# A change to a kernel

A Trainium2 kernel in Tile. Each change is traced through the code before it is run; then its result is given, and at the end why.

## The inputs

From the reference program:

~~~python
kernel_name = 'mk_cond_seq_d4_seqx_r4_2796f5'
~~~

The reference program's inputs, by name, type and shape:

~~~text
x: float32 [4, 512, 288]
cond_1152: float32 [4, 288]
L0_cond_w_adaln: float32 [288, 1728]
L0_cond_b_adaln: float32 [1728]
L0_cond_w_qkv: float32 [288, 864]
L0_cond_b_qkv: float32 [864]
L0_cond_w_proj: float32 [288, 288]
L0_cond_b_proj: float32 [288]
L0_cond_w_gate: float32 [288, 4]
L0_cond_w1: float32 [4, 288, 1152]
L0_cond_b1: float32 [4, 1152]
L0_cond_w2: float32 [4, 1152, 288]
L0_cond_b2: float32 [4, 288]
L1_cond_W_qkv: float32 [288, 864]
L1_cond_b_qkv: float32 [864]
L1_cond_W_proj: float32 [288, 288]
L1_cond_b_proj: float32 [288]
L1_cond_W_fc1: float32 [288, 1152]
L1_cond_b_fc1: float32 [1152]
L1_cond_W_fc2: float32 [1152, 288]
L1_cond_b_fc2: float32 [288]
L1_cond_W_ada: float32 [288, 1728]
L1_cond_b_ada: float32 [1728]
L2_cond_qkv_w: float32 [288, 864]
L2_cond_qkv_b: float32 [864]
L2_cond_proj_w: float32 [288, 288]
L2_cond_proj_b: float32 [288]
L2_cond_fc1_w: float32 [288, 1152]
L2_cond_fc1_b: float32 [1152]
L2_cond_fc2_w: float32 [1152, 288]
L2_cond_fc2_b: float32 [288]
L2_cond_ada_w: float32 [288, 1728]
L2_cond_ada_b: float32 [1728]
L3_cond_qkv_w: float32 [288, 864]
L3_cond_qkv_b: float32 [864]
L3_cond_out_w: float32 [288, 288]
L3_cond_out_b: float32 [288]
L3_cond_w1: float32 [288, 1152]
L3_cond_b1: float32 [1152]
L3_cond_w2: float32 [1152, 288]
L3_cond_b2: float32 [288]
L3_cond_ada_w: float32 [288, 1728]
L3_cond_ada_b: float32 [1728]
~~~

## The kernel

This version passes the check below. Parts that the changes do not touch are left out, as marked.

~~~python
from contextlib import ExitStack
import numpy as np
import concourse.bass as bass
import concourse.tile as tile
from concourse import mybir
from concourse._compat import with_exitstack
from concourse.masks import make_identity
F32 = mybir.dt.float32
AF = mybir.ActivationFunctionType
ALU = mybir.AluOpType
AX = mybir.AxisListType
B, S, C = 4, 512, 288
NH, HD = 16, 18
NE = 4
FF = 4 * C
P = 128
KP = 96
NK = C // KP
HP = 32
HG = P // HP
NG = NH // HG
NT = B * S // P
TB = S // P
NF = FF // P
NL = 4
EPS = 1e-6
ONE = HD
SCALE = HD**-0.5
OVER_HEADS = 2
KF = 2
RC = C - KF * P
NR = 3
CX = KF * P + NR * RC
HO = HD + 1
UQ = 2 * HG * HO
NQ = NG * UQ
NQB = -(-NQ // P)
LEAD = 6
N_UNITS = B * NG
N_STEPS = N_UNITS * TB
ATT_GAPS = 2 * (LEAD + N_STEPS + 1)
MLP_GAPS = 2 * NF
BT = 2 * P
N_BLOCKS = 2 * B * S // BT + NE - 1
INSIDE = (44, 56)
RATE = 1.6
SLACK = 8
EARLY = 4
TRIOS = [[0, 1, 2], [3, 4, 5], [6, 7, 8]]
DUOS = [[0, 1], [2, 3], [4, 5], [6, 7], [8]]
@with_exitstack
def tile_dit_blocks(ctx: ExitStack, tc: tile.TileContext, x_in, cond_t, sel_den, sel_b, w_gate, layers, out):
    nc = tc.nc
    const = ctx.enter_context(tc.tile_pool(name="const", bufs=1))
    wpool = ctx.enter_context(tc.tile_pool(name="wpool", bufs=1))
    work = ctx.enter_context(tc.tile_pool(name="work", bufs=2))
    small = ctx.enter_context(tc.tile_pool(name="small", bufs=2))
    psum = ctx.enter_context(tc.tile_pool(name="psum", bufs=1, space=bass.MemoryType.PSUM))
    dram = ctx.enter_context(tc.tile_pool(name="dram", bufs=2, space=bass.MemoryType.DRAM))
    ctx.enter_context(tc.manual_schedule())
    banks = psum.tile([P, 8, 512], F32, name="banks")
    n_layers = len(layers)
    flow = {"now": 0, "turn": 0, "others": (6, 7), "credit": 0.0, "rate": 0.0}
    chain, beside = [], []
    ready = {}
    products, lanes, loads, spreads, casts, moves = [], [], [], [], [], []
    open_product, open_lane, open_load, open_spread, open_cast, open_move = [], [], [], [], [], []
    WAIT = "wait"
    class Whole(float):
        pass
    BANK = "bank"
    def mark(key, delay=1):
        ready[key] = flow["now"] + delay
    def other():
        flow["turn"] += 1
        free = flow["others"]
        return banks[:, free[flow["turn"] % len(free)], :]
    def task(where, due, reads, gen):
        where.append((due, reads, gen))
        where.sort(key=lambda item: item[0])
    def take(where, late_only, slack=0):
        for i, (due, reads, gen) in enumerate(where):
            if late_only and due + slack > flow["now"]:
                return None
            if all(ready.get(key, 1 << 30) <= flow["now"] for key in reads):
                return where.pop(i)
        return None
    def fill(where, started, us, slack=0):
        while True:
            if not started:
                item = take(where, us <= 0, slack)
                if item is None:
                    return us
                started.append(item)
            if us <= 0 and started[0][0] + slack > flow["now"]:
                return us
            try:
# ... lines 98 to 104 left out
    def fill_others():
        fill(lanes, open_lane, 1.0, SLACK)
        fill(moves, open_move, 1.0, SLACK)
        fill(loads, open_load, 1000.0)
        fill(spreads, open_spread, 1000.0)
        fill(casts, open_cast, 1000.0)
    def gap(us):
        flow["now"] += 1
        before = flow["turn"]
        wanted = any(item[1] for item in chain + beside)
        fill(products, open_product, 0.0 if wanted else us)
        used = flow["turn"] != before or bool(open_product)
        fill_others()
        if chain or beside:
            close_all()
            follow(used)
    def whole_products(us):
        flow["now"] += 1
        fill_others()
        flow["now"] += 1
        done = 0.0
        while True:
            if not open_product:
                item = take(products, done > us)
                if item is None:
                    break
                open_product.append(item)
            elif done > us and open_product[0][0] > flow["now"]:
                break
            took = close()
# ... lines 135 to 139 left out
    def follow(used):
        flow["credit"] = min(flow["credit"] + flow["rate"], 3.0)
        bank = [not used]
        def piece(item):
            if item[1]:
                if not bank[0]:
                    return False
                bank[0] = item[1] = False
            cost = next(item[0], None)
            if cost is None:
                (chain if item in chain else beside).remove(item)
                return False
            if cost is BANK:
                item[1] = True
                return piece(item)
            if cost is WAIT:
                return False
            flow["credit"] -= cost
            return True
        for item in beside + chain:
            if item[1]:
                piece(item)
        for item in list(beside):
            if not item[1]:
                go_on = piece(item)
                while go_on and flow["credit"] > 0:
                    go_on = piece(item)
        for item in list(chain):
            while flow["credit"] > 0 and piece(item):
                pass
    def rebase(start):
        for key in ready:
            ready[key] += start - flow["now"]
        flow["now"] = start
    def close():
        us = 0.0
# ... lines 176 to 186 left out
    def close_all():
        while open_product:
            if next(open_product[0][2], None) is None:
                open_product.pop()
    silu_c = const.tile([P, KF + 1, B], F32, name="silu_c")
    nc.sync.dma_start(silu_c[:, :KF, :], cond_t[: KF * P, :].rearrange("(k p) b -> p k b", p=P))
    nc.sync.dma_start(silu_c[:RC, KF, :], cond_t[KF * P :, :])
    x = const.tile([P, NT, C], F32, name="x")
    wg = const.tile([P, KF + 1, NE], F32, name="wg")
    ident = const.tile([P, P], F32, name="ident")
    make_identity(nc, ident)
    ones = const.tile([P, P], F32, name="ones")
    nc.gpsimd.memset(ones, 1.0)
    minus_half = const.tile([P, TB], F32, name="minus_half")
    nc.gpsimd.memset(minus_half, -0.5)
    mxs = [const.tile([P, TB, HG], F32, name=f"mx{i}") for i in range(2)]
    spreads_of = [const.tile([P, 2, S], F32, name=f"qk{i}") for i in range(4)]
    def clear():
        for t in spreads_of:
            nc.gpsimd.memset(t, 0.0)
        mark("cleared")
        yield 0.5
# ... lines 209 to 211 left out
    def load_attention(l):
        w, t = layers[l], w_att[l]
        wqk = wpool.tile([P, NK, NQ + C], F32, tag="wqk", name=f"wqk{l}")
# ... lines 215 to 218 left out
        else:
            src = w["wqk"].rearrange("(k p) s (h d) -> p k s h d", p=KP, d=HP)
            bias = w["bqk"].rearrange("(o j d) s g -> o s g j d", o=1, d=HP)
            t["wqk"] = wqk[:, :, :NQ]
            wv = t["wv"] = wqk[:, :, NQ:]
            def load_unit(g, queue):
                for s in range(2):
                    at = slice(g * UQ + s * HG * HO, g * UQ + (s + 1) * HG * HO)
                    for k in range(NK):
                        queue.dma_start(
                            wqk[:KP, k, at].rearrange("p (j d) -> p j d", d=HO),
                            src[:, k, s, g * HG : (g + 1) * HG, :HO],
                        )
                    queue.dma_start(
                        wqk[KP : KP + 1, NK - 1, at].rearrange("p (j d) -> p j d", d=HO), bias[:, s, g, :, :HO]
                    )
                mark(("loaded", l, g), 6)
            def load_values():
                nc.sync.dma_start(wv[:KP], w["wv"].rearrange("(k p) f -> p k f", p=KP))
                nc.sync.dma_start(wv[KP : KP + 1, NK - 1, :], w["bv"])
            def load_whole(n):
                whole = work.tile([P, NK * S], F32, tag="hm", bufs=4, name="whole").rearrange(
                    "p (g k s f) -> p g k s f", g=n, k=NK, s=2
                )
                rows = w["wqk"].rearrange("(k p) s (g f) -> p k s g f", p=KP, f=P)
                for g in range(n):
                    for s in range(2):
                        nc.sync.dma_start(whole[:KP, g, :, s, :], rows[:, :, s, g, :])
                        nc.sync.dma_start(
                            whole[KP : KP + 1, g, NK - 1, s, :], w["bqk"][:, s, g : g + 1].rearrange("p o -> o p")
                        )
                return whole
            t["load unit"], t["load values"], t["load whole"] = load_unit, load_values, load_whole
            if l > 0:
                for g in range(NG):
                    load_unit(g, nc.sync)
                    if g == 0:
                        load_values()
                    if l == OVER_HEADS + 1 and g < NG - 1:
                        for _ in range(5):
                            yield WAIT
        mark(("loaded", l), 6)
        yield 0.0
    def load_projection(l):
        w, t = layers[l], w_att[l]
        wp = wpool.tile([P, NG, C], F32, tag="wp", name=f"wp{l}")
        t["wp"] = wp
        if l == OVER_HEADS:
            nc.sync.dma_start(wp[:KP, :NK, :], w["wp"].rearrange("(k p) f -> p k f", p=KP))
            nc.sync.dma_start(wp[KP : KP + 1, NK - 1, :], w["bp"])
        else:
            nc.sync.dma_start(wp, w["wp"].rearrange("(g p) f -> p g f", p=P))
        mark(("projection", l), 6)
        yield 0.0
    def scale_queries(l, g):
        at = slice(g * UQ, g * UQ + HG * HO)
        for k in range(NK):
            q = w_att[l]["wqk"][: KP + (1 if k == NK - 1 else 0), k, at]
            nc.gpsimd.tensor_scalar_mul(q, q, SCALE)
        mark(("weights", l, g), 1 if l == 0 else 5)
        yield 0.2
    w_mlp = {}
    def load_rest(src, name):
        rest = wpool.tile([P, 3, P], F32, tag="w1r", bufs=2, name=f"w1r_{name}")
        rows = src.rearrange("o r (i j c) -> j r (o i) c", i=3, j=3)
        for j in range(3):
            nc.sync.dma_start(rest[j * RC : (j + 1) * RC], rows[j])
        return rest
    def load_mlp(l, e):
        w = layers[l]
        f = 3 * P
        t = w_mlp[l, e] = {"w1": [], "w2": []}
        for i in range(NF // 3):
            full = wpool.tile([P, KF, f], F32, tag="w1", bufs=4, name=f"w1_{l}_{e}_{i}")
            cols = slice(i * f, (i + 1) * f)
            nc.sync.dma_start(full, w["w1"][e, : KF * P, cols].rearrange("(k p) f -> p k f", p=P))
            if i == 0:
                rest = load_rest(w["w1"][e : e + 1, KF * P :, :], f"{l}_{e}")
            t["w1"].append((full, rest[:, i, :]))
            w2 = wpool.tile([P, 3, C], F32, tag="w2", bufs=4, name=f"w2_{l}_{e}_{i}")
            nc.sync.dma_start(w2, w["w2"][e, cols, :].rearrange("(n p) c -> p n c", p=P))
            t["w2"].append(w2)
            if i == 1:
                t["b1"] = wpool.tile([P, NF], F32, tag="b1", bufs=2, name=f"b1_{l}_{e}")
                nc.sync.dma_start(t["b1"], w["b1"][e])
                t["b2"] = wpool.tile([P, C], F32, tag="b2", bufs=1, name=f"b2_{l}_{e}")
                nc.sync.dma_start(t["b2"], w["b2"][e : e + 1, :].to_broadcast([P, C]))
            yield 0.0
    mods, gates, gate_rows, rows_of, w_mod = {}, {}, {}, {}, {}
    def load_modulation(l, half, kinds, tag):
        w = layers[l]
        for kind in kinds:
            wa = w_mod[l, half, kind] = (wpool if tag == "w2" else work).tile(
                [P, KF + 1, C], F32, tag=tag, bufs=4, name=f"wa_{l}_{half}_{kind}"
            )
            if kind == 0:
                w_mod[l, half] = wpool.tile([P, C], F32, tag="bada", bufs=2, name=f"bada_{l}_{half}")
            at = slice((3 * half + kind) * C, (3 * half + kind + 1) * C)
            nc.sync.dma_start(wa[:, :KF, :], w["wada"][: KF * P, at].rearrange("(k p) f -> p k f", p=P))
            nc.sync.dma_start(wa[:RC, KF, :], w["wada"][KF * P :, at])
# ... lines 319 to 323 left out
    def mod_product(l, half, kinds):
        bada = w_mod[l, half]
        if kinds.start == 0:
            rows_of[l, half] = small.tile([P, CX], F32, tag="row", bufs=1, name=f"row_{l}_{half}")
        row = rows_of[l, half]
        pr = other()
        for k in range(KF + 1):
            rows = slice(0, P if k < KF else RC)
            for kind in kinds:
                nc.tensor.matmul(
# ... lines 334 to 336 left out
        for kind in kinds:
            at = slice(kind * HP, kind * HP + B)
            nc.vector.tensor_tensor(row[at, :C], pr[at, :C], bada[at, :], ALU.add)
            if kind < 2 and half == 1 and l:
                nc.gpsimd.tensor_copy(
                    row[at, C:].rearrange("p (r c) -> p r c", c=RC),
# ... lines 343 to 348 left out
    def modulation(l, half, kinds=range(3)):
# ... lines 350 to 362 left out
        row = rows_of[l, half]
        mod = mods[l, half] = wpool.tile([P, 2, KF + 1, B], F32, tag=f"mod{half}", bufs=4, name=f"mod_{l}_{half}")
# ... lines 365 to 368 left out
        for kind in range(2):
            at = slice(kind * HP, kind * HP + B)
            pt = other()
            for k, (c0, n) in enumerate(parts):
# ... lines 373 to 377 left out
    def gate_product(l, half):
        mod_product(l, half, range(2, 3))
        yield 1.5
    def to_memory(row, name):
        mem = dram.tile([row.shape[0], C], F32, tag=f"row_{name}", bufs=1, name=f"row_mem_{name}")
        nc.sync.dma_start(mem, row)
        return mem
    def gating(l, half):
        gate = gates[l, half] = wpool.tile([P, B, C], F32, tag=f"gate{half}", name=f"gate_{l}_{half}")
        nc.sync.dma_start(
            gate.rearrange("p b c -> p (b c)"),
            gate_rows[l, half].rearrange("(o b) c -> o (b c)", o=1).to_broadcast([P, B * C]),
        )
        mark(("gate", l, half), 8)
        yield 0.0
    tokens_mod = {}
    def token_modulation(b):
        tokens_mod[b] = [work.tile([P, C], F32, tag="ho", bufs=2, name=f"mod_{k}_{b}") for k in range(2)]
        for kind in range(2):
            nc.sync.dma_start(tokens_mod[b][kind], tokens_mod["rows"][kind][b : b + 1, :].to_broadcast([P, C]))
        mark(("token mod", b), 8)
        yield 0.0
    xh, ht = {}, {}
    held = []
    def norm(l, half, b):
        key = (l, half, b)
        n = f"{l}_{half}_{b}"
        mv = small.tile([P, TB, 2], F32, tag="mv", name=f"mv_{n}")
        for t in range(TB):
            st = small.tile([P, 6], F32, tag="st", bufs=4, name=f"st_{n}_{t}")
# ... lines 408 to 410 left out
        rstd = small.tile([P, TB], F32, tag="rstd", name=f"rstd_{n}")
        scalar = (l, half) in ((OVER_HEADS, 0), (OVER_HEADS, 1), (OVER_HEADS + 1, 0))
        if scalar:
            off = small.tile([P, TB], F32, tag="off", name=f"off_{n}")
# ... lines 415 to 426 left out
        xh[key] = work.tile([P, TB, CX], F32, tag="xh", bufs=1, name=f"xh_{n}")
# ... lines 428 to 457 left out
    def chunks(l, half, b):
        key = (l, half, b)
        mod = mods[l, half]
        if half == 0:
            ht[key] = work.tile([P, NK, S], F32, tag="ht", bufs=2, name=f"ht_{l}_{half}_{b}")
        else:
            ht[key] = work.tile([P, NK, S], F32, tag="hm", bufs=4, name=f"ht_{l}_{half}_{b}")
# ... lines 465 to 480 left out
    def add_gated(t0, n, pp, gate, name, bias=None):
        b = t0 // TB
        upd = work.tile([P, 2, C], F32, tag="upd", bufs=2, name=f"upd_{name}")
        if bias is not None:
            nc.vector.tensor_tensor(upd[:, :n, :], pp, bias.unsqueeze(1).to_broadcast([P, n, C]), ALU.add)
            pp = upd[:, :n, :]
        nc.vector.tensor_tensor(upd[:, :n, :], pp, gate[:, b : b + 1, :].to_broadcast([P, n, C]), ALU.mult)
        nc.gpsimd.tensor_tensor(x[:, t0 : t0 + n, :], x[:, t0 : t0 + n, :], upd[:, :n, :], ALU.add)
    def heads(va):
        return va[:, :, : NH * HO].rearrange("p t (h d) -> p t h d", d=HO)
    def attention(l, start):
        w = w_att[l]
        PACE = (0.3, 1.0)
        qk, sums, done, ex, rec = {}, {}, {}, {}, {}
        SUMS = banks[:, 5, :]
# ... lines 496 to 499 left out
        def at_step(s):
            return start + 2 * (s - first_step) + 1
        def constants():
            va = work.tile([P, TB, NH * HO + HP - HO], F32, tag="va", bufs=1, name=f"va_{l}")
            vas.append(va)
            nc.gpsimd.memset(va, 0.0)
            nc.gpsimd.memset(heads(va)[:, :, :, ONE : ONE + 1], 1.0)
            mark(("va", l))
            yield 0.5
        def count(b):
            counts[b] += 1
            if counts[b] == TB + NQB + (2 if b < len(direct) // 2 else 0):
                mark(("first products", l, b))
        def product(to, st, mv, us):
            for k in range(NK):
                rows = slice(0, KP + (1 if k == NK - 1 else 0))
                nc.tensor.matmul(to, st(rows, k), mv(rows, k), start=k == 0, stop=k == NK - 1)
                if k < NK - 1:
                    yield us
        def values(b, t):
            pv = other()[:, :C]
            h = ht[l, 0, b]
            yield from product(
                pv, lambda r, k: h[r, k, t * P : (t + 1) * P], lambda r, k: w["wv"][r, k, :], 0.48
            )
            nc.vector.tensor_copy(heads(vas[0])[:, t, :, :HD], pv.rearrange("p (h d) -> p h d", d=HD))
            mark(("values", l, b, t), 0)
            count(b)
            yield 0.48
        packed = {}
        def queries_keys(b, m):
            h = ht[l, 0, b]
            n = min(P, NQ - m * P)
            pq = other()
            yield from product(
                pq[:n, :], lambda r, k: w["wqk"][r, k, m * P : m * P + n], lambda r, k: h[r, k, :], 0.86
            )
            t = packed[b, m] = work.tile([P, S], F32, tag="qc", bufs=3, name=f"qc_{l}_{b}_{m}")
            nc.scalar.copy(t[:n, :], pq[:n, :])
            mark(("packed", l, b, m), int(l + b > 0))
            count(b)
            yield 0.86
        def straight(u):
            h, t = ht[l, 0, 0], spreads_of[u]
            qk[u] = t
            for s in range(2):
# ... lines 546 to 549 left out
                if s:
                    mark(("spread", l, u), 1)
                    if u == direct[-1]:
                        warm = small.tile([P, 1], F32, tag="warm", bufs=1, name=f"warm_{l}")
# ... lines 554 to 573 left out
        def score(to, u, c, of, j):
            r = slice(j * HP, (j + 1) * HP)
            nc.tensor.matmul(to, qk[u][r, of, c * P : (c + 1) * P], qk[u][r, 1 - of, :], start=True, stop=True)
        def maxima(step, bank, runs):
            u, c = divmod(step + LEAD, TB)
            assert ("spread", l, u) in ready
            for j in range(HG):
                score(banks[:, bank + j, :], u, c, 0, j)
            j = 0
            for n in runs:
                nc.vector.tensor_reduce(mxs[u % 2][:, c, j : j + n], banks[:, bank + j : bank + j + n, :], AX.X, ALU.max)
                j += n
            if c == TB - 1:
                mark(("maxima", l, u), 0 if step >= 0 else 3)
        def ahead(step, c):
            u = (step + LEAD) // TB
            for j in range(0, HG, 2):
                pair = [other() for _ in range(2)]
                for i in range(2):
                    score(pair[i], u, c, 0, j + i)
                for i in range(2):
                    nc.vector.tensor_reduce(mxs[u % 2][:, c, j + i : j + i + 1], pair[i], AX.X, ALU.max)
                if j == HG - 2 and c == TB - 1:
                    mark(("maxima", l, u), 4)
                yield Whole(1.3)
        def weights(step, to, runs):
# ... lines 600 to 603 left out
            for i in range(2):
                ex[step, i] = work.tile([P, 2, S], F32, tag="ex", bufs=6, name=f"ex_{l}_{step}_{i}")
# ... lines 606 to 613 left out
        def set_maxima(u):
            pm = other()
            for c in range(TB):
                nc.tensor.transpose(pm[:HG, c * P : (c + 1) * P], mxs[u % 2][:, c], ident)
            t = work.tile([P, S], F32, tag="qm", bufs=1, name=f"maxima_{l}_{u}")
            nc.scalar.copy(t[:HG, :], pm[:HG, :])
            for j in range(HG):
                nc.sync.dma_start(qk[u][j * HP + ONE : j * HP + ONE + 1, 0, :], t[j : j + 1, :])
            mark(("set", l, u), 0)
            yield 0.5
        def sum_values(step, to, first, last):
# ... lines 625 to 637 left out
            if u not in done:
                done[u] = work.tile([P, S], F32, tag="ot", bufs=7, name=f"ot_{l}_{u}")
# ... lines 640 to 644 left out
        def denominators(u):
            pd = other()
            for c in range(TB):
                nc.tensor.transpose(pd[:, c * P : (c + 1) * P], done[u][:, c * P : (c + 1) * P], ident)
            r1 = small.tile([P, TB, HG, 1], F32, tag="r1", name=f"r1_{l}_{u}")
            nc.vector.reciprocal(
                r1, pd.rearrange("p (c j d) -> p c j d", c=TB, j=HG)[:, :, :, ONE : ONE + 1]
            )
            rec[u] = work.tile([P, TB, HG, HP], F32, tag="rows", bufs=1, name=f"rec_{l}_{u}")
            nc.gpsimd.tensor_copy(rec[u], r1.to_broadcast([P, TB, HG, HP]))
            mark(("reciprocals", l, u), 2)
            yield 0.5
        def normalise(u):
            pd = other()
            for c in range(TB):
                nc.tensor.transpose(
                    pd[:, c * P : (c + 1) * P], rec[u][:, c].rearrange("p j d -> p (j d)"), ident
                )
            nc.vector.tensor_tensor(done[u], pd, done[u], ALU.mult)
            mark(("outputs", l, u))
            yield 0.5
        def project(b, t):
            pp = other()[:, :C]
            for g in range(NG):
                nc.tensor.matmul(
                    pp, done[b * NG + g][:, t * P : (t + 1) * P], w["wp"][:, g, :], start=g == 0, stop=g == NG - 1
                )
                if g < NG - 1:
                    yield 0.48
            add_gated(b * TB + t, 1, pp.unsqueeze(1), gates[l, 0], f"a_{l}_{b}_{t}")
            if t == TB - 1:
                mark(("x", l, 1, b))
            yield 0.48
# ... lines 678 to 685 left out
            def sum_pair(step, to):
                sum_values(step - 1, to, True, False)
                sum_values(step, to, False, True)
# ... lines 689 to 729 left out
        def ring_of(b, m):
            m, b = (m - 3, b) if m >= 3 else (m - 3 + NQB, b - 1)
            if b < 0:
                return None
            return b * NG + min(NG - 1, ((m + 1) * P - 1) // UQ)
# ... lines 735 to 809 left out
    def attention_over_heads(l):
        w = w_att[l]
        GH = 4
        QUERIES = [banks[:, 6, :], banks[:, 5, :]]
        qkv, sc, pv, o, scratch, rt = {}, {}, {}, {}, {}, {}
        tiles = [(b, t) for b in range(B) for t in range(TB)]
# ... lines 816 to 833 left out
        def weigh(i, g):
            hs = slice(g * GH, (g + 1) * GH)
            if g == 0:
                sc[i] = work.tile([P, NH, NH], F32, tag="hs", bufs=4, name=f"hs_{l}_{i}")
            prod = work.tile([P, GH, NH, HD], F32, tag="va", bufs=1, name=f"pq_{l}_{i}_{g}")
            nc.vector.tensor_tensor(
                prod,
                QUERIES[i % 2][:, :C].rearrange("p (h d) -> p h d", d=HD)[:, hs, :].unsqueeze(2).to_broadcast([P, GH, NH, HD]),
                qkv[i][:, 0].unsqueeze(1).to_broadcast([P, GH, NH, HD]),
                ALU.mult,
            )
            nc.vector.tensor_reduce(sc[i][:, hs, :], prod, AX.X, ALU.add)
        def shift(i):
            top = small.tile([P, NH, 1], F32, tag="ht1", name=f"ht1_{l}_{i}")
            nc.vector.tensor_reduce(top, sc[i], AX.X, ALU.max)
            nc.gpsimd.tensor_tensor(sc[i], sc[i], top.to_broadcast([P, NH, NH]), ALU.subtract)
        def weighted(i, g):
            hs = slice(g * GH, (g + 1) * GH)
            prod = work.tile([P, GH, HD, NH], F32, tag="ex", bufs=6, name=f"pv_{l}_{i}_{g}")
            engine = nc.vector if i >= len(tiles) - 2 and g % 2 else nc.gpsimd
            engine.tensor_tensor(
                prod,
                sc[i][:, hs, :].unsqueeze(2).to_broadcast([P, GH, HD, NH]),
                qkv[i][:, 1].rearrange("p h d -> p d h").unsqueeze(1).to_broadcast([P, GH, HD, NH]),
                ALU.mult,
            )
            pv[i, g] = prod
        def summed(i, g):
            hs = slice(g * GH, (g + 1) * GH)
            if g == 0:
                o[i] = work.tile([P, NH, HD], F32, tag="ho", bufs=2, name=f"ho_{l}_{i}")
            nc.vector.tensor_reduce(o[i][:, hs, :], pv.pop((i, g)), AX.X, ALU.add)
        def denominators(i):
            den = o["den", i] = small.tile([P, NH, 1], F32, tag="hd1", name=f"hd1_{l}_{i}")
            nc.vector.tensor_reduce(den, sc[i], AX.X, ALU.add)
            nc.vector.reciprocal(den, den)
        def finish(i):
            b, t = tiles[i]
            if t == 0:
                scratch[b] = dram.tile([NH, S, HD], F32, tag="scratch", name=f"scratch_{l}_{b}")
            den = o.pop(("den", i))
            engine = nc.vector if i == len(tiles) - 1 else nc.gpsimd
            engine.tensor_tensor(o[i], o[i], den.to_broadcast([P, NH, HD]), ALU.mult)
            nc.sync.dma_start(scratch[b][:, t * P : (t + 1) * P, :].rearrange("h t d -> t h d"), o[i])
        def read(b):
            rows = work.tile([P, TB, C + 1], F32, tag="rows", bufs=1, name=f"rows_{l}_{b}")
            nc.sync.dma_start(
                rows[:, :, :C],
                scratch[b].rearrange("h t d -> (h t d)").rearrange("(n p c) -> p n c", p=P, c=C),
            )
            nc.gpsimd.memset(rows[:, :, C : C + 1], 1.0)
            xh["rows", b] = rows
        def turned(b, k):
            if k == 0:
                rt[b] = work.tile([P, NK, S], F32, tag="ht", bufs=2, name=f"rt_{l}_{b}")
            n = KP + (1 if k == NK - 1 else 0)
            to = other()
            for t in range(TB):
                nc.tensor.transpose(to[:n, t * P : (t + 1) * P], xh["rows", b][:, t, k * KP : k * KP + n], ident)
            nc.scalar.copy(rt[b][:n, k, :], to[:n, :])
        def project(b, t):
            pp = other()[:, :C]
            for k in range(NK):
                n = KP + (1 if k == NK - 1 else 0)
                nc.tensor.matmul(
                    pp, rt[b][:n, k, t * P : (t + 1) * P], w["wp"][:n, k, :], start=k == 0, stop=k == NK - 1
                )
            upd = work.tile([P, 2, C], F32, tag="upd", bufs=2, name=f"upd_a_{l}_{b}_{t}")
            nc.scalar.copy(upd[:, 0, :], pp)
            nc.gpsimd.tensor_tensor(upd[:, 0, :], upd[:, 0, :], gates[l, 0][:, b, :], ALU.mult)
            nc.gpsimd.tensor_tensor(x[:, b * TB + t, :], x[:, b * TB + t, :], upd[:, 0, :], ALU.add)
        def until(*keys):
            while any(ready.get(key, 1 << 30) > flow["now"] for key in keys):
                yield WAIT
        def turn_normed(half, b):
            yield from until(("mod", l, half), ("xh", l, half, b))
            turn = chunks(l, half, b)
            for k in range(NK):
                yield BANK
                next(turn)
                yield -0.9
        def before(b):
            yield from until(("x", l, 0, b))
            if b >= 2:
                yield from until(("first products", l, b - 2))
            yield from norm(l, 0, b)
            yield from turn_normed(0, b)
# ... lines 921 to 939 left out
        def stream():
# ... lines 941 to 970 left out
            def exps():
                for j in range(at["weighed"], at["weighed"] + 2):
                    nc.scalar.activation(sc[j], sc[j], AF.Exp)
                at["weighed"] += 2
            def waiting():
                return at["weighted"] < 4 * at["weighed"]
# ... lines 977 to 979 left out
                def next_kept():
                    s = left.pop(0)
                    if s:
                        yield BANK
                    kept(i + 1, s)
                    yield -1.5
# ... lines 986 to 1015 left out
            while at["summed"] < 4 * n:
                if not waiting() and at["weighed"] < n:
                    yield WAIT
                    yield WAIT
# ... lines 1020 to 1026 left out
    SP = mybir.EngineType.SP
    ROWS = N_BLOCKS * BT
    HALF = B // 2 - 1
    DONE = [max(4 * b + 4 + NE - 1, EARLY + NE) for b in range(B)]
    lg = const.tile([P, NT, NE], F32, name="lg")
    chosen = const.tile([P, 2, NT, NE], F32, name="chosen")
    shares = const.tile([P, 2, NT], F32, name="shares")
    places = const.tile([P, 2, NT], mybir.dt.int32, name="places")
    tick = const.tile([P, 1], F32, name="tick")
    arenas, arena_at, arena_used = [], {}, [0, 0]
    lower = const.tile([P, NE, NE], F32, name="lower")
    steps_of = const.tile([P, 8], F32, name="steps_of")
    count_up = const.tile([P, N_BLOCKS], F32, name="count_up")
    firsts = const.tile([P, N_BLOCKS], F32, name="firsts")
    seen, opened, beyond, tail = (const.tile([P, NE], F32, name=n) for n in ("seen", "opened", "beyond", "tail"))
    n_open = const.tile([P, 1], F32, name="n_open")
    expert_of = const.tile([P, N_BLOCKS], F32, name="expert_of")
    early = const.tile([P, N_BLOCKS], F32, name="early")
    lists = [const.tile([1, N_BLOCKS], mybir.dt.int32, name=f"list{i}") for i in range(2)]
    x_mem = dram.tile([ROWS, C], F32, tag="x_mem", bufs=1, name="x_mem")
    y_mem = dram.tile([ROWS, C], F32, tag="y_mem", bufs=1, name="y_mem")
    scatters, stores = [], []
    blocks, thirds, hx, block_at = {}, {}, {}, {}
    def order_after(inst, others):
        for o in others:
            tc.add_manual_dep(
                inst.ins, o.ins.name,
                mybir.DependencyInfo(mybir.DependencyClass.Sync, mybir.DependencyReason.DATA),
                reason="rows of memory by index",
            )
    def unordered(inst, group, but=()):
        keep = [o.ins for o in but]
        tc.declare_no_dep(inst.ins, group=group, keep=keep, reason="distinct rows of memory")
        tc.add_to_no_dep_group(group, inst.ins)
# ... lines 1061 to 1080 left out
    def clear_memory():
        zeros = work.tile([P, NK * S], F32, tag="hm", bufs=4, name="zeros")[:, :S]
        nc.gpsimd.memset(zeros, 0.0)
        for name, mem in (("x_mem", x_mem), ("y_mem", y_mem)):
            flat = mem.rearrange("r c -> (r c)").rearrange("(p f) -> p f", p=P)
            n = ROWS * C // P
            for at in range(0, n, S):
                m = min(S, n - at)
                nc.sync.dma_start(flat[:, at : at + m], zeros[:, :m])
                yield WAIT
            mark(("cleared", name))
    def logits(b):
        key = (0, 1, b)
        h = work.tile([P, NK, S], F32, tag="hm", bufs=4, name=f"hl_{b}")
# ... lines 1095 to 1107 left out
        lt = work.tile([P, S], F32, tag="qm", bufs=1, name=f"lt_{b}")[:NE, :]
# ... lines 1109 to 1116 left out
    def tiny(shape, tag):
        n = int(np.prod(shape))
        if tag not in arena_at:
            n = max(n, NE * N_BLOCKS) if tag.startswith("taken") else n
            if arena_used[0] + n > arena_used[1]:
                arenas.append(
                    work.tile([P, NH, NH], F32, tag="hs", bufs=4, name=f"arena{len(arenas)}").rearrange("p a b -> p (a b)")
# ... lines 1124 to 1137 left out
        more, same = tiny(shape[1:], "taken"), tiny(shape[1:], "taken2")
# ... lines 1139 to 1150 left out
        both = tiny([TB, NE], "both")
# ... lines 1152 to 1159 left out
        both = blocks["both", b].rearrange("p t e -> p (t e)")
# ... lines 1161 to 1170 left out
    def place(b):
        counts = blocks.pop(("counts", b))
        ts = slice(b * TB, (b + 1) * TB)
        V = nc.vector
        def by_tile(t):
            return t.unsqueeze(1).to_broadcast([P, TB, NE])
# ... lines 1177 to 1194 left out
        at, open_at = tiny([TB, NE], "at"), tiny([TB, NE], "open_at")
# ... lines 1196 to 1201 left out
        sel, of = tiny([2, TB, NE], "sel"), tiny([2, TB], "of")
# ... lines 1203 to 1215 left out
        more = tiny([NE, N_BLOCKS], "taken2")
# ... lines 1217 to 1255 left out
        both = blocks.pop(("both", b))
# ... lines 1257 to 1275 left out
    def listing(last):
        V = nc.vector
        one = slice(0, 1)
        N = N_BLOCKS
        grid = [1, N, N]
        def row(name):
            return tiny([N], name)[one]
        def square(name):
            return work.tile([P, 2, C], F32, tag="upd", bufs=2, name=f"{name}_{last}")[one].rearrange(
                "p a c -> p (a c)"
            )[:, : N * N].rearrange("p (i j) -> p i j", i=N)
        def mine(t):
            return t.unsqueeze(2).to_broadcast(grid)
        def theirs(t):
            return t.unsqueeze(1).to_broadcast(grid)
        here, pos, sq = row("here"), row("pos"), square("sq")
        used = early[one]
        if not last:
            room = tiny([NE, N], "taken")[one]
            g4 = tiny([NE], "total")[one]
            V.tensor_scalar(here, firsts[one], float(BT), None, ALU.add)
            shape = [1, NE, N]
            V.tensor_tensor(
# ... lines 1299 to 1334 left out
    def load_block(i):
# ... lines 1336 to 1342 left out
        room = work.tile([P, NK, S], F32, tag="hm", bufs=4, name=f"block_{i}").rearrange("p k s -> p (k s)")
        xs = room[:, : 2 * CX].rearrange("p (t c) -> p t c", t=2)
        hx[i] = room[:, 2 * CX : 2 * CX + NK * BT].rearrange("p (k s) -> p k s", k=NK)
        d = nc.sync.dma_start(
            xs[:, :, :C], x_mem[bass.ds(block_at[i][0] * BT, BT), :].rearrange("(p t) c -> p t c", t=2)
        )
        order_after(d, scatters)
# ... lines 1350 to 1353 left out
    def load_third(n):
        i, j = divmod(n, 3)
        w, e = layers[0], bass.ds(block_at[i][1], 1)
        f = 3 * P
        cols = slice(j * f, (j + 1) * f)
        w1 = wpool.tile([P, KF, f], F32, tag="w1", bufs=4, name=f"w1_b{i}_{j}")
        nc.sync.dma_start(w1, w["w1"][e, : KF * P, cols].rearrange("o (k p) f -> p (o k) f", p=P))
        if j == 0:
            rest = load_rest(w["w1"][e, KF * P :, :], f"b{i}")
            b1 = wpool.tile([P, NF], F32, tag="b1", bufs=2, name=f"b1_b{i}")
            nc.sync.dma_start(b1, w["b1"][e].rearrange("o p f -> p (o f)"))
            thirds[i] = (rest, b1)
        w2 = wpool.tile([P, 3, C], F32, tag="w2", bufs=4, name=f"w2_b{i}_{j}")
        nc.sync.dma_start(w2, w["w2"][e, cols, :].rearrange("o (n p) c -> p (o n) c", p=P))
        thirds[i, j] = (w1, w2)
        mark(("third", n), 0)
        yield 0.0
    def load_b2(i):
        b2 = wpool.tile([P, C], F32, tag="b2", name=f"b2_b{i}")
        nc.sync.dma_start(b2, layers[0]["b2"][bass.ds(block_at[i][1], 1), :].to_broadcast([P, C]))
        blocks["b2", i] = b2
        yield 0.0
    def turn_block(i):
# ... lines 1377 to 1381 left out
        to = other()
        for k in range(KF):
            for t in range(2):
                nc.tensor.transpose(to[:, k * BT + t * P : k * BT + (t + 1) * P], xs[:, t, k * P : (k + 1) * P], ident)
        nc.scalar.copy(hx[i][:, :KF, :].rearrange("p k s -> p (k s)"), to)
        yield 0.6
        to = other()
        n = NR * RC
        for t in range(2):
            nc.tensor.transpose(to[:n, t * P : (t + 1) * P], xs[:, t, KF * P :], ident)
        nc.scalar.copy(hx[i][:n, KF, :], to[:n, :BT])
        mark(("turned", i))
        yield 0.3
    def expert_block(i):
        PY, UP = 0, 2
        US = 0.5
        def wait_for(key):
            while ready.get(key, 1 << 30) > flow["now"]:
                gap(US)
        def up(g, fs):
            wait_for(("third", 3 * i + g))
            rest, b1 = thirds[i][:2]
            w1 = thirds[i, g][0]
            for j in range(3):
                for k in range(KF):
                    nc.tensor.matmul(
                        banks[:, UP + j, :BT], w1[:, k, j * P : (j + 1) * P], hx[i][:, k, :], start=k == 0, stop=False
                    )
                gap(US)
            for j in range(3):
                r = slice(j * RC, (j + 1) * RC)
                nc.tensor.matmul(banks[:, UP + j, :BT], rest[r, g, :], hx[i][r, KF, :], start=False, stop=True)
            if g == 2:
                mark(("block read", i), 0)
            hid = []
            for j, f in enumerate(fs):
                t = work.tile([P, S], F32, tag="ot", bufs=7, name=f"hid_b{i}_{f}")[:, :BT]
                nc.scalar.activation(t, banks[:, UP + j, :BT], AF.Gelu_apprx_tanh, bias=b1[:, f : f + 1])
                hid.append(t)
            return hid
        def down(g, fs, hid):
            w2 = thirds[i, g][1]
            for j, f in enumerate(fs):
                for t in range(2):
                    nc.tensor.matmul(
                        banks[:, PY + t, :C], hid[j][:, t * P : (t + 1) * P], w2[:, j, :], start=f == 0, stop=f == NF - 1
                    )
                if f < NF - 1:
                    gap(US)
            mark(("third free", 3 * i + g), 0)
            if g == 2:
                y = blocks["y", i] = work.tile([P, 2, C], F32, tag="upd", bufs=2, name=f"y_b{i}")
                nc.vector.tensor_tensor(
                    y, banks[:, PY : PY + 2, :C], blocks.pop(("b2", i)).unsqueeze(1).to_broadcast([P, 2, C]), ALU.add
                )
                mark(("block out", i))
                gap(US)
        wait_for(("turned", i))
        for g, fs in enumerate(TRIOS):
            hid = up(g, fs)
            if pending_down:
                pending_down.pop()()
            pending_down.append(lambda g=g, fs=fs, hid=hid: down(g, fs, hid))
    def store_block(i):
        d = nc.sync.dma_start(
            y_mem[bass.ds(block_at[i][0] * BT, BT), :].rearrange("(p t) c -> p t c", t=2), blocks.pop(("y", i))
        )
        unordered(d, "y_mem", stores[-1:])
        stores.append(d)
        mark(("stored", i), 6)
        yield 0.0
    def gather(b):
        for h in range(2):
            room = work.tile([P, NK, S], F32, tag="hm", bufs=4, name=f"outs_{b}_{h}").rearrange("p k s -> p (k s)")
# ... lines 1456 to 1510 left out
            def load(i=i):
                yield from load_block(i)
                mark(("block", i), 0)
# ... lines 1514 to 1526 left out
    def mlp(l, e, b, groups, hook=None, home="ot"):
        h, w, gate = ht[l, 1, b], w_mlp[l, e], gates[l, 1]
        func = AF.Gelu if l == 2 else AF.Gelu_apprx_tanh
        US = 0.5
        def up(fs):
            for j, f in enumerate(fs):
                full = w["w1"][f // 3][0]
                for k in range(KF):
                    nc.tensor.matmul(
                        banks[:, 4 + j, :], full[:, k, (f % 3) * P : (f % 3 + 1) * P], h[:, k, :],
                        start=k == 0, stop=False,
                    )
                gap(US)
            hid = []
            for j, f in enumerate(fs):
                r = slice((f % 3) * RC, (f % 3 + 1) * RC)
                nc.tensor.matmul(banks[:, 4 + j, :], w["w1"][f // 3][1][r, :], h[r, KF, :], start=False, stop=True)
            if home == "hm":
                room = work.tile([P, NK, S], F32, tag="hm", bufs=4, name=f"hid_{l}_{e}_{b}_{fs[0]}")
            for j, f in enumerate(fs):
                if home == "hm":
                    t = room[:, j, :]
                else:
                    t = work.tile([P, S], F32, tag="ot", bufs=7, name=f"hid_{l}_{e}_{b}_{f}")
                nc.scalar.activation(t, banks[:, 4 + j, :], func, bias=w["b1"][:, f : f + 1])
                hid.append(t)
            return hid
        def down(fs, hid):
            for f, hf in zip(fs, hid):
                for t in range(TB):
                    nc.tensor.matmul(
                        banks[:, t, :C], hf[:, t * P : (t + 1) * P], w["w2"][f // 3][:, f % 3, :],
                        start=f == 0, stop=f == NF - 1,
                    )
                if f < NF - 1:
                    gap(US)
            if hook is not None and fs[-1] % 3 == 2:
                hook(fs[-1] // 3)
            if fs[-1] == NF - 1:
                for i in range(TB // 2):
                    t0 = b * TB + 2 * i
                    add_gated(t0, 2, banks[:, 2 * i : 2 * i + 2, :C], gate, f"m_{l}_{e}_{b}_{i}", w["b2"])
                    if l == n_layers - 1:
                        nc.sync.dma_start(
                            out[t0 * P : (t0 + 2) * P, :].rearrange("(t p) c -> p t c", p=P), x[:, t0 : t0 + 2, :]
                        )
                mark(("x", l + 1, 0, b))
                gap(US)
        for fs in groups:
            hid = up(fs)
            if pending_down:
                pending_down.pop()()
            pending_down.append(lambda fs=fs, hid=hid: down(fs, hid))
    def half_mlp(l, b, half, hook=None):
        h, w, gate = ht[l, 1, b], w_mlp[l, 0], gates[l, 1]
        func = AF.Gelu if l == 2 else AF.Gelu_apprx_tanh
        PY, UP = 0, 2
        US = 0.3
        s = slice(half * BT, (half + 1) * BT)
        def up(fs):
            for j, f in enumerate(fs):
                full = w["w1"][f // 3][0]
                for k in range(KF):
                    nc.tensor.matmul(
                        banks[:, UP + j, :BT], full[:, k, (f % 3) * P : (f % 3 + 1) * P], h[:, k, s],
                        start=k == 0, stop=False,
                    )
                gap(US)
            for j, f in enumerate(fs):
                r = slice((f % 3) * RC, (f % 3 + 1) * RC)
                nc.tensor.matmul(banks[:, UP + j, :BT], w["w1"][f // 3][1][r, :], h[r, KF, s], start=False, stop=True)
            hid = []
            for j, f in enumerate(fs):
                t = work.tile([P, S], F32, tag="ot", bufs=7, name=f"hid_{l}_{b}_{half}_{f}")[:, :BT]
                nc.scalar.activation(t, banks[:, UP + j, :BT], func, bias=w["b1"][:, f : f + 1])
                hid.append(t)
            return hid
        def down(fs, hid):
            if fs[0] == 0:
                for t in range(2):
                    r = slice(t * HP, t * HP + 1)
                    nc.tensor.matmul(banks[:, PY + t, :C], ones[r, :], w["b2"][r, :], start=True, stop=False)
            for f, hf in zip(fs, hid):
                for t in range(2):
                    nc.tensor.matmul(
                        banks[:, PY + t, :C], hf[:, t * P : (t + 1) * P], w["w2"][f // 3][:, f % 3, :],
                        start=False, stop=f == NF - 1,
                    )
                if f < NF - 1:
                    gap(US)
                if hook is not None and f % 3 == 2:
                    hook(f // 3)
            if fs[-1] == NF - 1:
                t0 = b * TB + 2 * half
                y = work.tile([P, 2, C], F32, tag="upd", bufs=2, name=f"upd_m_{l}_{b}_{half}")
                nc.scalar.copy(y, banks[:, PY : PY + 2, :C])
                nc.gpsimd.tensor_tensor(y, y, gate[:, b : b + 1, :].to_broadcast([P, 2, C]), ALU.mult)
                nc.gpsimd.tensor_tensor(x[:, t0 : t0 + 2, :], x[:, t0 : t0 + 2, :], y, ALU.add)
                if half == 1:
                    mark(("x", l + 1, 0, b), 5)
                gap(US)
        for fs in DUOS:
            hid = up(fs)
            if pending_down:
                pending_down.pop()()
# ... lines 1632 to 1639 left out
    def load_tokens(b):
        nc.sync.dma_start(
            x[:, b * TB : (b + 1) * TB, :], x_in[b * S : (b + 1) * S, :].rearrange("(t p) c -> p t c", p=P)
        )
        mark(("x", 0, 0, b), 0 if b == 0 else 6)
# ... lines 1645 to 1655 left out
    def load_later():
        load_tokens(1)
        yield WAIT
        nc.sync.dma_start(wg[:, :KF, :], w_gate[: KF * P, :].rearrange("(k p) e -> p k e", p=P))
        nc.sync.dma_start(wg[:RC, KF, :], w_gate[KF * P :, :])
        for b in range(2, B):
            for _ in range(8):
                yield WAIT
            load_tokens(b)
    task(loads, -100, [("spread", 0, 2)], load_later())
    steps = {}
    for l in range(n_layers):
# ... lines 1668 to 1684 left out
        before = [("x", l - 1, 1, B - 1)] if l else []
        task(casts, base + 20, [("gate row", l, 0)] + before + ([("step", 0, 6)] if l == 0 else []), gating(l, 0))
        before = [("x", l, 0, B - 1)] if l else []
# ... lines 1688 to 1708 left out
        task(loads, base, [("mlp", l - 1)], load_mlp(l, 0))
    flow["now"] = -1
    list(clear())
    while ready.get(("ht", 0, 0, 0), 1 << 30) > flow["now"]:
        gap(0.5)
    rebase(starts["attention", 0] - 12)
    for _ in range(12):
        gap(1.0)
    def lead_attention(l, **more):
        rebase(starts["attention", l])
        steps[l](**more)
        assert flow["now"] == starts["mlp", l]
        flow["others"] = (7,)
    def flush(l):
        while pending_down:
            pending_down.pop()()
        close_all()
        mark(("mlp", l), 0)
    def loader(l, e):
        tiles = load_mlp(l, e)
        next(tiles)
        return lambda i: next(tiles, None)
    lead_attention(0)
    flow["others"] = (5, 6, 7)
    for i in range(N_BLOCKS):
        expert_block(i)
    flush(0)
    def early_mlp(b):
        assert ready[("ht", 1, 1, b)] <= flow["now"]
        mlp(1, 0, b, TRIOS, home="hm")
        while pending_down:
            pending_down.pop()()
        mark(("early MLP", b), 0)
    def begin_chain():
        flow["others"] = (2, 7)
        flow["rate"] = 1.0
        chain.append([attention_over_heads(OVER_HEADS), False])
    lead_attention(1, inside={step: lambda b=b: early_mlp(b) for b, step in enumerate(INSIDE)}, tail=begin_chain)
    flow["rate"] = RATE
    flow["others"] = (4, 7)
    for b in range(len(INSIDE), B):
        while ready.get(("ht", 1, 1, b), 1 << 30) > flow["now"]:
            gap(0.5)
        for half in range(2):
            half_mlp(1, b, half, hook=loader(2, 0) if (b, half) == (B - 1, 1) else None)
    flush(1)
    for b in range(B):
        while any(ready.get(key, 1 << 30) > flow["now"] for key in (("ht", 2, 1, b), ("gate", 2, 1))):
            gap(0.5)
        rebase(starts["mlp", 2] + 2 * b * MLP_GAPS)
        for half in range(2):
            half_mlp(2, b, half)
    flush(2)
    assert not chain and not beside
    lead_attention(3)
    for b in range(B):
        mlp(3, 0, b, TRIOS)
    flush(3)
    assert not products and not lanes and not loads and not spreads
_NAMES = [
    dict(qkv="L0_cond_{}_qkv", proj="L0_cond_{}_proj", ada="L0_cond_{}_adaln", fc1="L0_cond_{}1", fc2="L0_cond_{}2"),
# ... lines 1770 to 1773 left out
def _lay_out(inputs):
    def get(l, part, which):
        pattern = _NAMES[l][part]
        if "{W}" in pattern:
            return np.asarray(inputs[pattern.replace("{W}", "W" if which == "w" else "b")])
        return np.asarray(inputs[pattern.format(which)])
# ... lines 1780 to 1792 left out
    for l in range(NL):
        w, bias = get(l, "qkv", "w"), get(l, "qkv", "b")
        e = NE if l == 0 else 1
        arrays.update({
# ... lines 1797 to 1803 left out
        if l == OVER_HEADS:
            arrays.update({
                f"{l}_wqkv": w,
                f"{l}_bqkv": bias.reshape(1, 3 * C),
                f"{l}_wp": get(l, "proj", "w"),
                f"{l}_bp": get(l, "proj", "b").reshape(1, C),
# ... lines 1810 to 1813 left out
        bqk = np.zeros((2, NH, HP), np.float32)
        bqk[..., :HD] = bias[: 2 * C].reshape(2, NH, HD)
        bqk[1, :, ONE] = -1.0
        wp = np.zeros((NH, HP, C), np.float32)
        wp[:, :HD, :] = get(l, "proj", "w").reshape(NH, HD, C)
        wp[0, ONE, :] = get(l, "proj", "b")
        arrays.update({
            f"{l}_wqk": wqk.reshape(C, 2, NH * HP),
            f"{l}_bqk": bqk.reshape(2, NG, P).transpose(2, 0, 1),
            f"{l}_wv": w[:, 2 * C :],
            f"{l}_bv": bias[2 * C :].reshape(1, C),
            f"{l}_wp": wp.reshape(NH * HP, C),
        })
    return {k: np.ascontiguousarray(v) for k, v in arrays.items()}
def _build(tc, nc, ins, out, n_layers=NL):
    layers = [
        {k.removeprefix(f"{l}_"): ap for k, ap in ins.items() if k.startswith(f"{l}_")} for l in range(n_layers)
    ]
    tile_dit_blocks(
        tc, ins["x"], ins["cond_t"], ins["sel_den"], ins["sel_b"], ins["w_gate"], layers, out
    )
def kernel(**inputs):
    import concourse.bacc as bacc
    from concourse.bass_utils import run_bass_kernel_spmd
    nc = bacc.Bacc("TRN2", target_bir_lowering=False, num_devices=1)
    laid = _lay_out(inputs)
    ins = {
        k: nc.dram_tensor(f"in_{k}", v.shape, mybir.dt.from_np(v.dtype), kind="ExternalInput").ap()
        for k, v in laid.items()
    }
    out = nc.dram_tensor("out_x", (B * S, C), F32, kind="ExternalOutput").ap()
# ... lines 1845 to 1849 left out
~~~

## The check

Each version is built for the chip and then run in the instruction-level simulator with its race detector on. The run must end, and the outputs must be finite and agree with the reference within bounds. A version can fail by a data race, a semaphore race, a deadlock, NaN or inf, wrong values, a read of memory that it has not written, or a refusal by the build. The simulator fills memory that was never written with NaN and refuses most reads of bytes that still belong to an earlier tile. Tile gives a tile its slot at its first write; tiles of one tag take their slots in the order in which the code first writes them, while other ready work may be reordered; a deadlock over slots is found when the kernel is built.

## Change 1, to the kernel above

~~~diff
--- before.py
+++ after.py
@@ -60,7 +60,7 @@
     ctx.enter_context(tc.manual_schedule())
     banks = psum.tile([P, 8, 512], F32, name="banks")
     n_layers = len(layers)
-    flow = {"now": 0, "turn": 0, "others": (6, 7), "credit": 0.0, "rate": 0.0}
+    flow = {"now": 0, "turn": 0, "others": (6, 7), "credit": 0.0, "rate": 0.0, "up": 0}
     chain, beside = [], []
     ready = {}
     products, lanes, loads, spreads, casts, moves = [], [], [], [], [], []
@@ -1584,21 +1584,25 @@
         US = 0.3
         s = slice(half * BT, (half + 1) * BT)
         def up(fs):
+            flow["up"] = 1 - flow["up"]
+            to = banks[:, UP + flow["up"], :]
             for j, f in enumerate(fs):
                 full = w["w1"][f // 3][0]
                 for k in range(KF):
                     nc.tensor.matmul(
-                        banks[:, UP + j, :BT], full[:, k, (f % 3) * P : (f % 3 + 1) * P], h[:, k, s],
-                        start=k == 0, stop=False,
+                        to[:, j * BT : (j + 1) * BT], full[:, k, (f % 3) * P : (f % 3 + 1) * P], h[:, k, s],
+                        start=k == 0 and j == 0, stop=False,
                     )
                 gap(US)
             for j, f in enumerate(fs):
                 r = slice((f % 3) * RC, (f % 3 + 1) * RC)
-                nc.tensor.matmul(banks[:, UP + j, :BT], w["w1"][f // 3][1][r, :], h[r, KF, s], start=False, stop=True)
+                nc.tensor.matmul(
+                    to[:, j * BT : (j + 1) * BT], w["w1"][f // 3][1][r, :], h[r, KF, s], start=False, stop=True
+                )
             hid = []
             for j, f in enumerate(fs):
                 t = work.tile([P, S], F32, tag="ot", bufs=7, name=f"hid_{l}_{b}_{half}_{f}")[:, :BT]
-                nc.scalar.activation(t, banks[:, UP + j, :BT], func, bias=w["b1"][:, f : f + 1])
+                nc.scalar.activation(t, to[:, j * BT : (j + 1) * BT], func, bias=w["b1"][:, f : f + 1])
                 hid.append(t)
             return hid
         def down(fs, hid):
~~~

### Trace

1. The diff, hunk by hunk.
 - Hunk 1 adds the key `"up": 0` to the `flow` dictionary. It is host state only and touches no buffer.
 - Hunk 2 toggles `flow["up"]` at the top of `half_mlp`'s `up`, and sets `to = banks[:, UP + flow["up"], :]` with `UP = 2`, so one of banks 2 and 3.
 - The first matmuls write `to[:, j * BT : (j + 1) * BT]` with `BT = 256`, and their start flag becomes `k == 0 and j == 0`.
 - The 32-row matmuls on `w["w1"][f // 3][1][r, :]` write the same two column halves.
 - The activation reads the same halves. Pool tags, SBUF tiles, `hid` shapes and DRAM are unaltered.

2. Shapes and bounds. A bank row is 512 fp32, and j = 0 takes columns 0:256 while j = 1 takes 256:512. `DUOS` is `[[0, 1], [2, 3], [4, 5], [6, 7], [8]]`, so j never exceeds 1. Each output is 256 columns within one 2 KiB bank, and the ScalarE read is fp32 from PSUM. Both are legal, and no access goes out of range.

3. Toggle by hand. The first `up` sets `flow["up"]` to 1 and uses bank 3. The second uses bank 2, the third bank 3, the fourth bank 2, and the fifth (`[8]`, j = 0 only) bank 3. With five per half, the next half begins on bank 2. The rotation stays unbroken over halves and layers, and `to` is bound once per call, so later toggles do not move it. For `[8]` columns 256:512 are neither written nor read.

4. Does the missing start on j = 1 add stale data? The order for `[0, 1]` is: j = 0, k = 0 with start; j = 0, k = 1; `gap`; j = 1, k = 0 without start; j = 1, k = 1; `gap`; then the two rest matmuls. The weight slice has 128 columns, so the output spans all four quadrants. The Trainium skill's page on PSUM states that a starting matmul clears the written bits of the whole 2 KiB bank over the quadrants written, and that a later one without it overwrites where the bit is clear. So j = 1, k = 0 overwrites, k = 1 adds, and the rest matmul adds. j = 0's bits in columns 0:256 are set by its own k = 0, and no second start clears them. The sums are right, given that nothing else touches the bank in between.

5. Can a `gap` put another product into bank 2 or 3? Before layer 1's `half_mlp`, `flow["others"] = (4, 7)` is set, and no printed line changes it before layer 2's calls. `other()` therefore yields banks 4 and 7, `QUERIES` are banks 6 and 5, and `down` uses banks 0 and 1. `begin_chain` earlier allowed bank 2, but it appends to `chain`, and from then `gap` runs `close_all()`, so a product opened on bank 2 by a `gap` is finished in it. `stream` and `kept` are partly left out, and no bank is guessed for them.

6. ScalarE reads against the PE. Both activations come after both rest matmuls in program order. The `up` that reuses the bank is two calls later, and its j = 0 write covers columns 0:256 while an activation might still read 256:512. Within one tensor, same-bank accesses of two different engines are serialized by the dependency tracking, and `banks` is one tensor. That pair is ordered.

7. PE against PE in the same bank. Most pairs are K = 128 matmuls (`full[:, k, ...]` and `h[:, k, s]` cover all 128 partitions). These take all row groups, so they cannot run beside another.
 The rest matmuls differ: `r = slice((f % 3) * RC, (f % 3 + 1) * RC)` with `RC = 288 - 256 = 32`. For `[0, 1]`, j = 0 reads partitions 0:32 and j = 1 reads 32:64, both with K = 32. Do these sit on different row tiles? The TensorE page says that the row tile follows from the operands' start partition at 0/32/64/96, and that matmuls in distinct row groups run concurrently, about 4 ns apart.
 For the other groups: `[2, 3]` gives rows 64:96 and 0:32, `[4, 5]` gives 32:64 and 64:96, and `[6, 7]` gives 0:32 and 32:64. Every pair is on two different row tiles.

8. Which bank do the pair write? Before the change it was `banks[:, UP + j, :BT]`, thus banks 2 and 3, one per row tile. Now both write `to`, for the first call bank 3: columns 0:256 from row tile 0 and 256:512 from row tile 32, on all 128 partitions. The columns are disjoint, but the Trainium skill's PSUM page says that different row tiles cannot access one PSUM bank at the same time, that software must synchronize them, and that such writes into one bank × quadrant raise the collision error at 4 or more columns per matmul. These have 256.

9. Does anything order the two? They are consecutive in the second `for j, f` loop, with no `gap` and no full-array matmul between them. Both are TensorE instructions, so the dependency tracking leaves them to queue order. That is enough for ordinary pairs but not across row tiles, because they overlap in the array. In-order start and completion do not prevent overlap: with about 4 ns between starts and over 100 ns of streaming for 256 columns, both drain into bank 3 together. The suspicion stands.

10. The remaining row-tiled writes. `half_mlp`'s `down` writes `ones[r, :]` products for t = 0, 1 into `PY + t`, separate banks. `score` in `maxima` uses `bank + j`, and in `ahead` two separate `other()` banks. `expert_block` uses `UP + j` and `mlp` uses `4 + j`. The printed row tiles in a group each have their own bank; only the changed line breaks that. A rest matmul following a K = 128 matmul in the same bank shares row groups with it and cannot overlap it.

11. Weighing. Arithmetic, bits, rotation and ScalarE ordering all hold, so finite wrong values would not come from the start flag. The fault is the unordered pair of 32-row matmuls from two row tiles into one bank. It occurs in the first `half_mlp(1, 2, 0)` call and in every two-element group, on every schedule. The forecast is a PSUM bank conflict reported as a data race. What remains uncertain is whether the simulator's detector models row-tile concurrency; if it does not, the version would pass.

Verdict before the run: it fails with a data race (chance of passing: 27 in 100).

### Result

The version failed with a data race.

~~~text
PsumBankConflict: PSUM bank conflict (core 0): PE WRITE(banks_74) and the earlier PE WRITE(banks_74) both use PSUM bank 3, partitions 0-31, and nothing orders them: the earlier instruction is PE instruction #3728 and engine PE is only synchronized with PE instructions through #3716. PSUM collision: two Tensor Engine matmuls from different row tiles (stationary operands at SBUF partitions 0 and 32, tiling mode 32x128) write the same PSUM bank quadrant (partitions 0-127 and 0-127) without ordering. The PE array runs different row tiles of one tiling mode concurrently; on trn2 this is NRT error 1004 (PSUM_COLLISION) at 4 or more fp32 columns per matmul and silently wrong sums at 1-2 columns.
Prior Instruction I-8000 :  PE Matmult out=[dt.float32@banks_74_set+1536:[[4096, 128], [1, 256]]] in=[dt.float32@ht_1_1_2_7906_set+1024:[[1536, 32], [1, 256]], dt.float32@w1r_1_0_5573_set:[[384, 32], [1, 128]]] start_tensor_calc=False stop_tensor_calc=True tile_size=(32, 128) tile_position=(0, 0) 
Current Instruction I-8001 :  PE Matmult out=[dt.float32@banks_74_set+1792:[[4096, 128], [1, 256]]] in=[dt.float32@ht_1_1_2_7906_set+50176:[[1536, 32], [1, 256]], dt.float32@w1r_1_0_5573_set+12288:[[384, 32], [1, 128]]] start_tensor_calc=False stop_tensor_calc=True tile_size=(32, 128) tile_position=(32, 0)  update:S[PE_49]+=2
~~~

## Trying a fix

Steps 7 to 9 found this: I-8000 and I-8001 are the two rest matmuls of `[0, 1]`, stationary operands at partitions 0 and 32, writing bank 3 at +1536 and +1792. A bank's pair needs one row tile, hence equal `f % 3`; regrouping `DUOS` supplies that.

~~~diff
--- before.py
+++ after.py
@@ -48,5 +48,5 @@
 EARLY = 4
 TRIOS = [[0, 1, 2], [3, 4, 5], [6, 7, 8]]
-DUOS = [[0, 1], [2, 3], [4, 5], [6, 7], [8]]
+DUOS = [[0, 3], [1, 4], [2, 5], [6], [7], [8]]
 @with_exitstack
 def tile_dit_blocks(ctx: ExitStack, tc: tile.TileContext, x_in, cond_t, sel_den, sel_b, w_gate, layers, out):
~~~

Each shared bank now gets both rest matmuls from one row tile, where queue order suffices; reuse two calls later waits for the activations. Block 0 still comes first and 8 last, and gaps per half stay the same. `hook(0)` comes later, but after every use of its third, and at most four `hid` tiles are pending. The new risk is slot order among left-out loads, or a hidden use of bank 2 or 3; both look small. Chance of passing: 83 in 100.

The patched version stopped with an error in the simulator.

~~~text
RuntimeError: I-8001: start=False matmul into banks_74 outside an open accumulation group in that PSUM bank (none started, already stopped, or the data belongs to another group): missing start=True?
~~~

### A second try, on top of the first

The row-tile conflict is gone; the first try's cause held, and a second fault that it hid now shows. The message refuses I-8001, by its number most likely the rest matmul of j = 1 in the first `half_mlp` call. For `[0, 3]` the order is: j = 0, k = 0 opens bank 3's group with `start`; the other three full matmuls join it without one; the rest matmul of j = 0 carries `stop=True` and closes it; that of j = 1 then comes with `start=False` into a closed group. Change 1 made two outputs one group in `start=k == 0 and j == 0` but left `stop=True` on each. The repair here is to stop only at the last rest matmul. A second `start` would clear the bank's bits and lose the partial sum of j = 1. No other printed bank is shared so.

~~~diff
--- before.py
+++ after.py
@@ -1598,5 +1598,6 @@
                 r = slice((f % 3) * RC, (f % 3 + 1) * RC)
                 nc.tensor.matmul(
-                    to[:, j * BT : (j + 1) * BT], w["w1"][f // 3][1][r, :], h[r, KF, s], start=False, stop=True
+                    to[:, j * BT : (j + 1) * BT], w["w1"][f // 3][1][r, :], h[r, KF, s], start=False,
+                    stop=j == len(fs) - 1,
                 )
             hid = []
~~~

One start and one stop now frame all six matmuls of a pair, and three of a single, where `len(fs) - 1` is 0. Both activations follow the stop, so they read a closed group. The stop flag changes no data on trn2, so sums stay right. The remaining risk is the part not yet run: load slots under the later `hook(0)`, and left-out products that may touch bank 2 or 3. Chance of passing: 85 in 100.

The patched version passed the check.

The run confirms the two edits together on the simulator's schedule, slots included; the patched version was not run on a chip. The patch cures the race: both 32-row matmuls of a pair now share a row tile, so queue order suffices. It gives up part of the packing: blocks 6 and 7 now go alone in half a bank, as 8 already did, and a half takes six groups instead of five. The stop edit was not tested without the new `DUOS`. The first try says that a bank's pair needs one row tile; that is one repair, and separate banks or an explicit order would also do.

## Why change 1 failed

The rule that decides the race is in the message and in the Trainium skill's page on PSUM: different row tiles may not write one bank × quadrant at once, and software must order them. Before the change, `banks[:, UP + j, :BT]` gave each j its own bank.

The second fault has its own rule, from the first try's run: in this kernel the simulator refuses a matmul without start that falls outside an open accumulation group in its bank. Outputs that share one start, as in this kernel, therefore need one stop here, on the last matmul.

The collision would be expected on a chip too: the page reports error 1004, measured at four or more fp32 columns, and each write here has 256. The stop flag is different, since the page says that it has no observable effect on hardware. This kernel on a chip is not run.

The trace in hindsight. The forecast was right. Steps 7 to 9 decided it, and their facts hold: two row starts, one `to`, no full-array matmul between. Recounted: `ht` offset 50176 is 32 × 1536 + 1024, `w1r` offset 12288 is 32 × 384, and 256 columns at 2.4 GHz take about 107 ns. The result settles the doubt of step 11: the detector does model row tiles.

Step 4 weighed only the start flags. Its sums follow the hardware rule, but it left out `stop=True` on both rest matmuls, which the simulator refuses once the first has closed the bank's group. Change 1 would thus have failed even without the race, and the last sentence of step 11, that it would pass if the detector did not model row tiles, missed this. The pass of the patched version bears out the single start. Step 10 rests partly on left-out lines: "two separate `other()` banks" in `ahead` needs at least two banks in `flow["others"]`, and `steps` is partly left out. Step 5 also leaves `stream` and `kept` open.

To carry over. When a change packs the outputs of several small-K matmuls into the same quadrants of one PSUM bank, compare the start partitions of their operands: different row tiles of one tiling mode need different banks or an explicit order, even with disjoint columns and one issuing queue. Then, where the outputs' sums are open at once in the same quadrants, check that they have one start, on the first matmul, and one stop, on the last; sums finished one after the other may each have their own.
